# A change to a kernel

A Trainium2 kernel in raw Bass. Each change is traced through the code before it is run; then its result is given, and at the end why.

## The inputs

From the reference program:

~~~python
kernel_name = 'mk_seq_postln_d1_jaxref_r8_f17f9a'
_drawn_inputs = setup_inputs
def setup_inputs(seed: int=0):
    np.random.seed(seed)
    _w = jnp.asarray
    def _L0_attn_setup():
        import jax, jax.numpy as jnp
        import numpy as np
        H, KV, HD, HID = (32, 8, 128, 512)
        THETA, FACTOR, HI_FF, LO_FF, ORIG_MAX = (500000.0, 8.0, 4.0, 1.0, 1024)
        def _llama3_inv_freq():
            inv = 1.0 / THETA ** (np.arange(0, HD, 2, dtype=np.float64) / HD)
            wavelen = 2.0 * np.pi / inv
            low_wl = ORIG_MAX / LO_FF
            high_wl = ORIG_MAX / HI_FF
            smooth = (ORIG_MAX / wavelen - LO_FF) / (HI_FF - LO_FF)
            scaled = np.where(wavelen > low_wl, inv / FACTOR, inv)
            mid = (wavelen <= low_wl) & (wavelen >= high_wl)
            scaled = np.where(mid, (1 - smooth) * inv / FACTOR + smooth * inv, scaled)
            return scaled.astype(np.float32)
        def _rope_cos_sin(T):
            inv = _llama3_inv_freq()
            pos = np.arange(T, dtype=np.float32)
            freqs = pos[:, None] * inv[None, :]
            emb = np.concatenate([freqs, freqs], axis=-1)
            return (jnp.asarray(np.cos(emb)), jnp.asarray(np.sin(emb)))
        def _rotate_half(x):
            x1, x2 = jnp.split(x, 2, axis=-1)
            return jnp.concatenate([-x2, x1], axis=-1)
        key = jax.random.key(seed)
        ks = jax.random.split(key, 5)
        s = 1.0 / np.sqrt(HID)
        return {'x': jax.random.normal(ks[0], (1, 256, HID), jnp.float32), 'wq': jax.random.normal(ks[1], (HID, H * HD), jnp.float32) * s, 'wk': jax.random.normal(ks[2], (HID, KV * HD), jnp.float32) * s, 'wv': jax.random.normal(ks[3], (HID, KV * HD), jnp.float32) * s, 'wo': jax.random.normal(ks[4], (H * HD, HID), jnp.float32) * s}
    _L0_attn_in = _L0_attn_setup()
    def _L0_ffn_setup():
        import jax, jax.numpy as jnp
        import numpy as np
        RMS_EPS = 1e-05
        key = jax.random.key(seed)
        k1, k2, k3, k4 = jax.random.split(key, 4)
        B, S, H, I = (1, 256, 512, 1792)
        x = jax.random.normal(k1, (B, S, H), dtype=jnp.float32)
        ln_w = jnp.ones((H,), dtype=jnp.float32)
        gate_w = jax.random.normal(k2, (I, H), dtype=jnp.float32) * 0.02
        up_w = jax.random.normal(k3, (I, H), dtype=jnp.float32) * 0.02
        down_w = jax.random.normal(k4, (H, I), dtype=jnp.float32) * 0.02
        return {'x': x, 'ln_w': ln_w, 'gate_w': gate_w, 'up_w': up_w, 'down_w': down_w}
    _L0_ffn_in = _L0_ffn_setup()
    _d = {'L0_attn_x': _L0_attn_in['x'], 'L0_attn_wq': _L0_attn_in['wq'], 'L0_attn_wk': _L0_attn_in['wk'], 'L0_attn_wv': _L0_attn_in['wv'], 'L0_attn_wo': _L0_attn_in['wo'], 'L0_ffn_ln_w': _L0_ffn_in['ln_w'], 'L0_ffn_gate_w': _L0_ffn_in['gate_w'], 'L0_ffn_up_w': _L0_ffn_in['up_w'], 'L0_ffn_down_w': _L0_ffn_in['down_w']}
    _x0 = _d['L0_attn_x']
    _d['L0_attn_x'] = jax.random.normal(jax.random.fold_in(jax.random.key(seed), 1), (1, 1024, 512), dtype=_x0.dtype)
    del _x0
    return _d
def setup_inputs(seed=0):
    import zlib
    import numpy as np
    out = dict(_drawn_inputs(seed))
    spreads = {'L0_ffn_ln_w': (1.0, 0.2)}
    factors = {}
    for name, (base, spread) in spreads.items():
        noise = np.random.default_rng([zlib.crc32(name.encode()), seed]).standard_normal(out[name].shape)
        drawn = base * np.exp(spread * noise) if base else spread * noise
        out[name] = jnp.asarray(drawn.astype(out[name].dtype))
    for name, factor in factors.items():
        out[name] = (out[name] * factor).astype(out[name].dtype)
    return out
~~~

## The kernel

This version passes the check below. Parts that the changes do not touch are left out, as marked.

~~~python
from contextlib import ExitStack
import concourse.bass as bass
from concourse import mybir
F32 = mybir.dt.float32
F32R = mybir.dt.float32r
BF16 = mybir.dt.bfloat16
ALU = mybir.AluOpType
ACT = mybir.ActivationFunctionType
AX = mybir.AxisListType
P = 128
HEADS, KV_HEADS, HD = 32, 8, 128
T, HID, INTER = 1024, 512, 1792
REP = HEADS // KV_HEADS
NT = T // P
NC = HID // P
HALF = T // 2
HT = NT // 2
GROUPS = KV_HEADS
PAIRS = INTER // (2 * P)
# ... lines 20 to 43 left out
    def mark(self, name, kind):
        self.marks[name] = (kind, self.n[kind])
    def marked(self, name):
        return self.at(*self.marks[name])
    def add(self, kind, count=1):
# ... lines 49 to 53 left out
        for kind, per in self.PER.items():
            self.n[kind] += per * (iterations - 1)
        for name, (kind, local) in self.marks.items():
# ... lines 57 to 59 left out
def extras(j, i, last=False):
# ... lines 61 to 80 left out
def finished(j, i, last=False):
# ... lines 82 to 84 left out
def ropes_due(stage, j, i, last=False):
# ... lines 86 to 89 left out
    for ago in range(max(steps[stage] for steps in ROPE_STEPS.values()), -1, -1):
        for kind, half, head in projected(ago):
            if ROPE_STEPS[kind][stage] == ago:
                before = sum(len(projected(a)) for a in range(1, ago))
                due.append((kind, half, head, before, before + (len(projected(0)) if ago else 0)))
    return due
# ... lines 96 to 104 stand in the diff
    width = P * (i + 1)
# ... lines 106 to 119 stand in the diff
        def sem(name):
            return ctx.enter_context(nc.semaphore(name))
        y = sb("y", [NT, HID])
        xT_hi, xT_lo = sb("xT_hi", [NC, T], F32R), sb("xT_lo", [NC, T], F32R)
        PT_hi, PT_lo = sb("PT_hi", [12, HALF], F32R), sb("PT_lo", [12, HALF], F32R)
        Q_hi, Q_lo = sb("Q_hi", [2, T], F32R), sb("Q_lo", [2, T], F32R)
        K_hi, K_lo = sb("K_hi", [2, T], F32R), sb("K_lo", [2, T], F32R)
# ... lines 127 to 129 left out
        cos_sb, sin_sb = sb("cos_sb", [T]), sb("sin_sb", [T])
        wq_raw, wq_hi, wq_lo = sb("wq_raw", [NC, HD]), sb("wq_hi", [NC, HD], F32R), sb("wq_lo", [NC, HD], F32R)
        wkv_raw, wkv_hi, wkv_lo = sb("wkv_raw", [NC, HD]), sb("wkv_hi", [NC, HD], F32R), sb("wkv_lo", [NC, HD], F32R)
# ... lines 133 to 139 stand in the diff
        row_sum, row_rcp = sb("row_sum", [2, NT]), sb("row_rcp", [2, NT])
        ln_w_sb = sb("ln_w_sb", [NC])
        stats, mean_var, sum_sq = sb("stats", [NT, 6]), sb("mean_var", [NT, 2]), sb("sum_sq", [NT])
        spread, inv_spread = sb("spread", [NT]), sb("inv_spread", [NT])
        zero = sb("zero", [1])
        eps_ln, eps_rms = sb("eps_ln", [1]), sb("eps_rms", [1])
        def part(tensor, at, shape):
            size = shape[0] * shape[1]
            flat = tensor[:].rearrange("p a b -> p (a b)")[:, at:at + size]
            return flat.rearrange("p (a b) -> p a b", b=shape[1])
        gT = [part(t, 0, (NC, 2 * P)) for t in (PT_hi, PT_lo)]
        uT = [part(t, NC * 2 * P, (NC, 2 * P)) for t in (PT_hi, PT_lo)]
        dT = [part(t, NC * 4 * P, (2, HID)) for t in (PT_hi, PT_lo)]
# ... lines 153 to 159 stand in the diff
        xbank = [[S[:, c // 2, (c % 2) * HALF:(c % 2 + 1) * HALF] for c in range(NC)],
                 [TP[:, 0], TP[:, 1], ACC[:, 0], ACC[:, 1]]]
        def pt_views(dst, i, u, bank):
            blocks = min(4, i + 1 - 4 * u)
# ... lines 164 to 176 stand in the diff
        exp_done = sem("exp_done")
        tp_done = sem("tp_done")
        tp_hi_done = sem("tp_hi_done")
        tp_lo_done = sem("tp_lo_done")
        x_done = sem("x_done")
        copy_done = sem("copy_done")
        split_hi_done = sem("split_hi_done")
        split_done = sem("split_done")
        y_done = sem("y_done")
        y_free = sem("y_free")
# ... lines 187 to 195 left out
        inv_done = sem("inv_done")
        ln_done = sem("ln_done")
        sq_done = sem("sq_done")
        nx_done = sem("nx_done")
# ... lines 200 to 204 left out
        out_ready, out_done = sem("out_ready"), sem("out_done")
        eps_done = sem("eps_done")
# ... lines 207 to 227 stand in the diff
            def load_wo(h):
# ... lines 229 to 234 stand in the diff
                    if j == 1:
                        sp.wait_ge(wkv_done, g * 2 + 2)
                        sp.dma_start(wkv_raw[:], wk_v[:, :, bass.ds(g * HD + HD, HD)]).then_inc(wkv_in, 16)
                    if j == 2:
                        sp.wait_ge(wkv_done, g * 2 + 3)
                        sp.dma_start(wkv_raw[:], wv_v[:, :, bass.ds(g * HD + HD, HD)]).then_inc(wkv_in, 16)
                    load_wo(g * REP + j)
                    load_wq(g * REP + (j + 2))
            for h in range((GROUPS - 1) * REP + 1, HEADS):
# ... lines 244 to 263 stand in the diff
                sp.dma_start(out_v[:, t, :], y[:, t, :]).then_inc(out_done, 16)
            sp.wait_ge(out_done, 16 * NT)
        @block.gpsimd
        def _(pool):
# ... lines 268 to 278 left out
            def split(kind, raw, hi, lo, arrived, done):
                pool.wait_ge(arrived, n[kind] * 16 + 16)
                nc.gpsimd.tensor_tensor(hi, raw, zero[:, 0:1].to_broadcast([P, NC * HD]), ALU.add).then_inc(w_hi_done, 1)
                pool.wait_ge(w_hi_done, n["wq"] + n["wo"] + n["wkv"] + 1)
                nc.gpsimd.tensor_tensor(lo, raw, hi.bitcast(F32), ALU.subtract).then_inc(done, 1)
                n.add(kind)
            def flat(a):
# ... lines 286 to 293 stand in the diff
            def rope_cos(half):
                r, cols = n.n["rope"] % 2, slice(half * HALF, (half + 1) * HALF)
                pool.wait_ge(copy_done, n["copy"] + 1)
                if n.n["rope"] >= 2:
                    pool.wait_ge(rope_lo_done, n["rope"] - 1)
# ... lines 299 to 338 left out
            def start(units):
                for kind, half in units:
                    if kind in "qk":
                        rope_cos(half)
                        rope_add()
                        rope_low(*[half_of(a, 0, half) for a in ((Q_hi, Q_lo) if kind == "q" else (K_hi, K_lo))])
                    n.add("copy")
# ... lines 346 to 358 stand in the diff
                n.enter(g)
                k_slot = pool.snap((g + 1) % 2)
# ... lines 361 to 365 left out
            def act_low(u, unit_no):
                pool.wait_ge(act_hi_done, unit_no)
                half, i2 = divmod(u, 2)
# ... lines 369 to 377 stand in the diff
            def exponent(j, i):
                slot, at = n.n["tile"] % 2, n.n["tile"] % 4
                act_e.wait_ge(max_done, n["tile"] + 1)
                width = P * (i + 1)
                src, dst = S[:, slot, 0:width], probs[:, slot, 0:width]
                if width > 512:
                    src = S[:, slot].rearrange("p (a b) -> p a b", a=2)[:, :, 0:width // 2]
                    dst = dst.rearrange("p (a b) -> p a b", a=2)
                nc.scalar.activation(dst, src, ACT.Exp, bias=neg_max[:, at:at + 1],
                                     accum_out=row_sum[:, j % 2, i:i + 1]).then_inc(exp_done, 1)
                n.add("tile")
# ... lines 389 to 394 left out
            def rope_high(hi, ago=0):
                act_e.wait_ge(rope_sum_done, n["rope"] - ago)
                nc.scalar.activation(hi, rope_c[:, (n.n["rope"] - 1 - ago) % 2], ACT.Copy).then_inc(rope_hi_done, 1)
            def copy_out(kind, half, bank=0):
                act_e.wait_ge(x_done, n["x"] + 1)
                dst = qk_raw[:, n.n["rope"] % 2] if kind in "qk" else V_stage[:, half * HALF:(half + 1) * HALF]
                if kind in "qk" and n.n["rope"] >= 2:
                    act_e.wait_ge(rope_sum_done, n["rope"] - 1)
# ... lines 403 to 423 stand in the diff
                        K_hi[:, bass.ds(k_slot, 1), cols].rearrange("p a b -> p (a b)")
                    rope_high(hi, later)
            def xT_high(half, count, banks, scale=False):
                for c in range(NC):
# ... lines 428 to 442 stand in the diff
                for j, i in LOOP_STEPS:
                    step(j, i, k_slot)
# ... lines 445 to 451 stand in the diff
                act_e.wait_ge(var_done, (half + 1) * HT)
                cols = slice(half * HT, (half + 1) * HT)
                deviation(cols, mean_var[:, cols, 1], eps_ln, 1.0)
            def rms_deviation(half):
                for t in range(half * HT, (half + 1) * HT):
                    act_e.wait_ge(ln_done, t + 1)
                    if t >= 2:
                        act_e.wait_ge(sq_done, t - 1)
                    nc.scalar.activation(V_stage[:, t % 2 * HID:(t % 2 + 1) * HID], y[:, t, :], ACT.Square,
                                         accum_out=sum_sq[:, t:t + 1]).then_inc(sq_done, 1)
# ... lines 462 to 506 stand in the diff
            for t in range(NT):
                act_e.wait_ge(var_done, NT + t + 1)
                deviation(slice(t, t + 1), mean_var[:, t, 1:2], eps_ln, 1.0)
        @block.vector
        def _(dve):
# ... lines 512 to 531 left out
            def rope_sin(part, half, ago=0):
                r, cols, h = (n.n["rope"] - 1 - ago) % 2, slice(half * HALF, (half + 1) * HALF), HD // 2
                src, dst = (slice(h, P), slice(0, h)) if part == 0 else (slice(0, h), slice(h, P))
                if part == 0:
                    dve.wait_ge(copy_done, n["copy"])
                nc.vector.tensor_tensor(rope_s[dst, r], qk_raw[src, r], sin_sb[src, cols], ALU.mult).then_inc(rope_s_done, 1)
# ... lines 538 to 548 stand in the diff
            def reciprocals(head, half):
                rows = slice(half * HT, (half + 1) * HT)
                nc.vector.reciprocal(row_rcp[:, head % 2, rows], row_sum[:, head % 2, rows]).then_inc(rcp_done, 1)
                n.add("recip")
            def add_rows(t, head, tail=False):
                dve.wait_ge(y_done, n["y"] + 1)
                dve.wait_ge(rcp_done, n["recip"])
                nc.vector.scalar_tensor_tensor(out=y[:, t, :], in0=ACC[:, y_bank(t, tail)],
                                               scalar=row_rcp[:, head % 2, t:t + 1], in1=y[:, t, :],
                                               op0=ALU.mult, op1=ALU.add).then_inc(y_free, 1)
                n.add("y")
# ... lines 560 to 573 left out
            nc.vector.memset(eps_ln[:], LN_EPS).then_inc(eps_done, 1)
            for half in range(2):
# ... lines 576 to 592 stand in the diff
                    step(j, i)
# ... lines 594 to 609 stand in the diff
                    dve.wait_ge(act_lo_done, p * 4 + (u - 1))
                nc.vector.tensor_tensor(rope_s[:, u % 2], S[:, u % 2, HALF:2 * HALF], rope_c[:, u % 2],
                                        ALU.mult).then_inc(prod_done, 1)
            def down_add(p, t):
                dve.wait_ge(y_done, p * NT + (y_base + t + 1))
                nc.vector.tensor_tensor(y[:, t, :], ACC[:, t % 2], y[:, t, :], ALU.add).then_inc(y_free, 1)
# ... lines 616 to 627 stand in the diff
                n.add("stats")
                dve.wait_ge(stats_done, n["stats"])
                nc.vector.bn_aggr(mean_var[:, t, :], stats[:, t, :]).then_inc(var_done, 1)
            def inverses(turn, cols):
                dve.wait_ge(std_done, turn)
                nc.vector.reciprocal(inv_spread[:, cols], spread[:, cols]).then_inc(inv_done, 1)
                dve.wait_ge(inv_done, turn)
# ... lines 635 to 642 stand in the diff
                    cols = slice(half * HALF, (half + 1) * HALF)
                    nc.vector.scalar_tensor_tensor(out=xT_lo[:, c, cols], in0=xbank[half][c], scalar=ln_w_sb[:, c:c + 1],
                                                   in1=xT_hi[:, c, cols].bitcast(F32), op0=ALU.mult,
                                                   op1=ALU.subtract).then_inc(xt_lo_done, 1)
# ... lines 647 to 670 stand in the diff
            xT_low(0)
            for t in tiles[1]:
                variances(t, y_base)
            inverses(3, cols[1])
# ... lines 675 to 698 stand in the diff
            for t in range(NT):
                down_add(PAIRS - 1, t)
# ... lines 701 to 705 left out
        def _(pe):
# ... lines 707 to 729 left out
            def transposes(i, tile):
                pe.wait_ge(exp_done, n.at("tile", tile + 1))
                for u in range(tp_banks(i)):
                    bank = n.n["pt"] % 2
                    if n.n["pt"] >= 2:
                        pe.wait_ge(tp_lo_done, n["pt"] - 1)
                    for b in range(4 * u, min(4 * u + 4, i + 1)):
                        last = nc.tensor.transpose(TP[:, bank, (b % 4) * P:(b % 4 + 1) * P],
                                                   probs[:, tile % 2, b * P:(b + 1) * P], ident[:])
# ... lines 739 to 745 stand in the diff
                if begin == 0 and kind in "qkv":
                    if kind == "q":
                        pe.wait_ge(wq_done, n["wq"] + 1)
                    else:
                        pe.wait_ge(wkv_done, n["wkv"] + 1)
# ... lines 751 to 758 stand in the diff
                    if kind == "vt":
                        key = (half * HT + k) * P
                        last = nc.tensor.transpose(acc[:, k * P:(k + 1) * P], V_stage[:, key:key + P], ident[:])
                    if kind == "pv":
                        skip = max(0, k - HT * half) * P
                        row = HT * half + k
                        last = product(acc[:, skip:HALF], [v[:, k, :] for v in (V_hi, V_lo)],
                                       [p[:, row, skip:HALF] for p in (PT_hi, PT_lo)], k == 0, k == count - 1)
                if end < count:
                    return
                last.then_inc(x_done, 1)
                released = "copy" if kind in "qkv" else "split"
                n.add(released)
                n.mark(("bank", bank), released)
                if kind == "pv":
                    n.mark((kind, half), released)
                if kind in "qk":
                    n.add("rope")
                    n.mark((kind, half, head % 2), "rope")
                if half == 1 and kind in "qkv":
                    n.add("wq" if kind == "q" else "wkv")
            def rows(t, tail=False):
                if t % HT == 0:
# ... lines 782 to 791 stand in the diff
                n.add("wo", t == NT - 1)
# ... lines 793 to 802 left out
            def transpose_rows(src, half, banks):
                for c in range(NC):
                    for t in range(HT):
                        last = nc.tensor.transpose(banks[c][:, t * P:(t + 1) * P],
# ... lines 807 to 821 stand in the diff
            with pe.Fori(0, GROUPS - 1) as g:
# ... lines 823 to 825 left out
                    step(j, i, slots)
# ... lines 827 to 854 stand in the diff
                last.then_inc(gu_done, 1)
            def down(p, t):
                if t % HT == 0:
                    pe.wait_ge(act_lo_done, p * 4 + (2 + t // HT * 2))
                pe.wait_ge(y_free, p * NT + (y_base + t))
                cols = slice(t * P, (t + 1) * P)
                for i2 in range(2):
# ... lines 862 to 911 stand in the diff
    inv = 1.0 / theta ** (np.arange(0, HD, 2, dtype=np.float64) / HD)
    wavelen = 2.0 * np.pi / inv
# ... lines 914 to 919 left out
    scale = float(HD) ** -0.25
# ... lines 921 to 925 left out
def kernel(**inputs):
    import numpy as np
    import concourse.bacc as bacc
    from concourse.bass_utils import run_bass_kernel_spmd
# ... lines 930 to 936 stand in the diff
        args.append(nc.dram_tensor(name, a.shape, mybir.dt.from_np(a.dtype), kind="ExternalInput").ap())
    args.append(nc.dram_tensor("out_0_dram", (1, T, HID), F32, kind="ExternalOutput").ap())
# ... lines 939 to 941 left out
~~~

## The check

Each version is built for the chip and then run in the instruction-level simulator with its race detector on. The run must end, and the outputs must be finite and agree with the reference within bounds. A version can fail by a data race, a semaphore race, a deadlock, NaN or inf, wrong values, a read of memory that it has not written, or a refusal by the build. The simulator fills memory that was never written with NaN and refuses most reads of bytes that still belong to an earlier tile. The race detector takes semaphore waits and drains, with what follows from them, as order. Queue order serves between TensorE's matmuls and transposes, except in the row-tile case below; on another engine it does not order a compute instruction's write after an earlier compute instruction's read, whatever the distance. It also counts as data races, when nothing orders them, two engines on one PSUM bank and 32-partition quadrant, reads included; two matmuls from different row tiles of one tiling mode into one bank and quadrant; and two Pool instructions in which different Q7 cores both read or both write the same 16 partitions, the cores being counted from each operand's start partition. A wait on an engine's compute instruction covers its earlier compute instructions. Most reads of SBUF or PSUM bytes last written under another tensor's name are refused, padding included.

## Change 1, to the kernel above

~~~diff
--- before.py
+++ after.py
@@ -96,9 +96,11 @@
 FIRST_HEAD = [(0, i) for i in range(NT)]
 LOOP_STEPS = [(j, i) for j in range(1, REP + 1) for i in range(NT)]
 LAST_STEPS = [(j, i) for j in range(1, REP) for i in range(NT)]
-START = [("q", 0), ("k", 0), ("k", 1), ("v", 0), ("v", 1), ("q", 1)]
+START = [("q", 0), ("k", 0), ("q", 1), ("k", 1), ("v", 0), ("v", 1)]
 def y_bank(t, tail=False):
-    return t % 2 if tail and t >= 2 else 1
+    if not tail:
+        return 1
+    return 1 - t % 2 if t < HT else t % 2
 def tp_banks(i):
     return i // 4 + 1
 def score_chunks(i):
@@ -106,14 +108,17 @@
     if width <= 512:
         return [(0, 0, width)]
     return [(0, 0, width // 2), (512, width // 2, width // 2)]
-def layer_kernel(nc, x, wq, wk, wv, wo, ln_w, gate_w, up_w, down_w, cos_t, sin_t, out):
+def layer_kernel(nc, x, x_t, wq, wk, wv, wo, ln_w, gate_t, up_t, down_t, cos_t, sin_t, out):
     x_v = x.rearrange("b (i p) d -> p (b i) d", p=P)
     out_v = out.rearrange("b (i p) d -> p (b i) d", p=P)
     wq_v = wq.rearrange("(c p) n -> p c n", p=P)
     wk_v = wk.rearrange("(c p) n -> p c n", p=P)
     wv_v = wv.rearrange("(c p) n -> p c n", p=P)
     ln_w_v = ln_w.rearrange("(c p) -> p c", p=P)
-    down_v = down_w.rearrange("(n p) i -> p n i", p=P)
+    x_t_v = x_t.rearrange("(c p) t -> p c t", p=P)
+    gate_v = gate_t.rearrange("(c p) i -> p c i", p=P)
+    up_v = up_t.rearrange("(c p) i -> p c i", p=P)
+    down_v = down_t.rearrange("(n p) k -> p n k", p=P)
     with ExitStack() as ctx:
         def sb(name, shape, dt=F32):
             return ctx.enter_context(nc.sbuf_tensor(name, [P] + shape, dt))
@@ -133,7 +138,7 @@
         wo_raw, wo_hi, wo_lo = sb("wo_raw", [HID]), sb("wo_hi", [2, HID], F32R), sb("wo_lo", [2, HID], F32R)
         probs = sb("probs", [2, T])
         qk_raw, rope_c, rope_s = sb("qk_raw", [2, HALF]), sb("rope_c", [2, HALF]), sb("rope_s", [2, HALF])
-        gate_raw, up_raw = sb("gate_raw", [2, HID]), sb("up_raw", [2, HID])
+        gate_raw, up_raw = sb("gate_raw", [NC, 2 * P]), sb("up_raw", [NC, 2 * P])
         ident = sb("ident", [P])
         ident_bf, mask_bf = sb("ident_bf", [P], BF16), sb("mask_bf", [P], BF16)
         neg_max = sb("neg_max", [4])
@@ -153,7 +158,8 @@
         act = [part(t, NC * 4 * P + 2 * HID, (2, T)) for t in (PT_hi, PT_lo)]
         nx = [b[:, k * HID:(k + 1) * HID] for b in (cos_sb, sin_sb) for k in range(2)]
         nx += [qk_raw[:, 0], qk_raw[:, 1]] + [w[:].rearrange("p a b -> p (a b)") for w in (wq_raw, wkv_raw)]
-        down_raw = part(probs, 0, (NC, 2 * P))
+        down_raw = part(probs, 0, (2, HID))
+        xT_raw = part(y, 0, (NC, T))
         S = ctx.enter_context(nc.psum_tensor("S", [P, 2, T], F32))
         TP = ctx.enter_context(nc.psum_tensor("TP", [P, 2, HALF], F32))
         ACC = ctx.enter_context(nc.psum_tensor("ACC", [P, 2, HALF], F32))
@@ -164,13 +170,14 @@
             row = (0 if i < HT else HT) + 4 * u
             col = (i % HT) * P
             return dst[:, row:row + blocks, col:col + P], TP[:, bank, 0:blocks * P].rearrange("p (a b) -> p a b", b=P)
-        x_in = [sem("x_in0"), sem("x_in1")]
+        x_in, x_t_in = sem("x_in"), [sem(f"x_t_in{part}") for part in range(4)]
         cos_in, sin_in, ln_w_in = sem("cos_in"), sem("sin_in"), sem("ln_w_in")
         wq_in, wkv_in, wo_in = sem("wq_in"), sem("wkv_in"), sem("wo_in")
         gate_in, up_in, down_in = sem("gate_in"), sem("up_in"), sem("down_in")
         const_done = sem("const_done")
         w_hi_done = sem("w_hi_done")
         wq_done, wkv_done, wo_done = sem("wq_done"), sem("wkv_done"), sem("wo_done")
+        fw_hi_done, fw_lo_done = sem("fw_hi_done"), sem("fw_lo_done")
         xt_done, xt_hi_done, xt_lo_done = sem("xt_done"), sem("xt_hi_done"), sem("xt_lo_done")
         score_done = sem("score_done")
         max_done = sem("max_done")
@@ -207,21 +214,16 @@
         block = ctx.enter_context(nc.Block())
         @block.sync
         def _(sp):
-            for half in range(2):
-                rows = slice(half * HT, (half + 1) * HT)
-                sp.dma_start(y[:, rows, :], x_v[:, rows, :]).then_inc(x_in[half], 16)
-                if half == 0:
-                    sp.dma_start(wq_raw[:], wq_v[:, :, 0:HD]).then_inc(wq_in, 16)
+            sp.dma_start(wq_raw[:], wq_v[:, :, 0:HD]).then_inc(wq_in, 16)
+            for part_no in range(4):
+                chunks, cols = slice(part_no % 2 * 2, part_no % 2 * 2 + 2), slice(part_no // 2 * HALF, (part_no // 2 + 1) * HALF)
+                sp.dma_start(xT_raw[:, chunks, cols], x_t_v[:, chunks, cols]).then_inc(x_t_in[part_no], 16)
+                if part_no == 1:
                     sp.dma_start(wkv_raw[:], wk_v[:, :, 0:HD]).then_inc(wkv_in, 16)
             sp.dma_start(cos_sb[:], cos_t).then_inc(cos_in, 16)
             sp.dma_start(sin_sb[:], sin_t).then_inc(sin_in, 16)
             sp.wait_ge(wkv_done, 1)
             sp.dma_start(wkv_raw[:], wv_v[:, :, 0:HD]).then_inc(wkv_in, 16)
-            with nc.allow_non_contiguous_dma(reason="512 words, once"):
-                sp.dma_start(ln_w_sb[:], ln_w_v).then_inc(ln_w_in, 16)
-            sp.dma_start(wo_raw[:], wo[0:HD, :]).then_inc(wo_in, 16)
-            sp.dma_start(gate_raw[:], gate_w[0:2 * P, :].rearrange("(a p) k -> p a k", p=P)).then_inc(gate_in, 16)
-            sp.dma_start(up_raw[:], up_w[0:2 * P, :].rearrange("(a p) k -> p a k", p=P)).then_inc(up_in, 16)
             def load_wq(h):
                 sp.wait_ge(wq_done, h)
                 sp.dma_start(wq_raw[:], wq_v[:, :, bass.ds(h * HD, HD)]).then_inc(wq_in, 16)
@@ -229,6 +231,13 @@
                 sp.wait_ge(wo_done, h)
                 sp.dma_start(wo_raw[:], wo[bass.ds(h * HD, HD), :]).then_inc(wo_in, 16)
             load_wq(1)
+            sp.dma_start(wo_raw[:], wo[0:HD, :]).then_inc(wo_in, 16)
+            sp.wait_ge(xt_lo_done, 2 * NC)
+            sp.dma_start(y[:], x_v).then_inc(x_in, 16)
+            with nc.allow_non_contiguous_dma(reason="512 words, once"):
+                sp.dma_start(ln_w_sb[:], ln_w_v).then_inc(ln_w_in, 16)
+            sp.dma_start(gate_raw[:], gate_v[:, :, 0:2 * P]).then_inc(gate_in, 16)
+            sp.dma_start(up_raw[:], up_v[:, :, 0:2 * P]).then_inc(up_in, 16)
             load_wq(2)
             with sp.Fori(0, GROUPS - 1) as g:
                 for j in range(1, REP + 1):
@@ -244,20 +253,21 @@
                 load_wo(h)
                 if h + 2 < HEADS:
                     load_wq(h + 2)
-            tp_base = HEADS * 12
             def load_gate_up(p):
-                sp.wait_ge(tp_done, p * 6 + (tp_base - 2))
-                rows = bass.ds(p * 2 * P, 2 * P)
-                sp.dma_start(gate_raw[:], gate_w[rows, :].rearrange("(a p) k -> p a k", p=P)).then_inc(gate_in, 16)
-                sp.dma_start(up_raw[:], up_w[rows, :].rearrange("(a p) k -> p a k", p=P)).then_inc(up_in, 16)
+                sp.wait_ge(fw_lo_done, p * 3 - 1)
+                cols = bass.ds(p * 2 * P, 2 * P)
+                sp.dma_start(gate_raw[:], gate_v[:, :, cols]).then_inc(gate_in, 16)
+                sp.dma_start(up_raw[:], up_v[:, :, cols]).then_inc(up_in, 16)
             def load_down(p):
-                sp.wait_ge(tp_done, p * 6 + tp_base)
-                sp.dma_start(down_raw, down_v[:, :, bass.ds(p * 2 * P, 2 * P)]).then_inc(down_in, 16)
+                sp.dma_start(down_raw, down_v[:, bass.ds(p * 2, 2), :]).then_inc(down_in, 16)
+            sp.wait_ge(tp_done, HEADS * 12)
             load_down(0)
             load_gate_up(1)
             with sp.Fori(1, PAIRS - 1) as p:
+                sp.wait_ge(fw_lo_done, p * 3)
                 load_down(p)
                 load_gate_up(p + 1)
+            sp.wait_ge(fw_lo_done, (PAIRS - 1) * 3)
             load_down(PAIRS - 1)
             for t in range(NT):
                 sp.wait_ge(out_ready, t + 1)
@@ -286,8 +296,9 @@
                 return a[:].rearrange("p a b -> p (a b)")
             def split_wq():
                 split("wq", flat(wq_raw), flat(wq_hi), flat(wq_lo), wq_in, wq_done)
-            def split_wkv():
-                split("wkv", flat(wkv_raw), flat(wkv_hi), flat(wkv_lo), wkv_in, wkv_done)
+            def split_wkv(first=False):
+                hi, lo = (wo_hi[:, 1], wo_lo[:, 1]) if first else (flat(wkv_hi), flat(wkv_lo))
+                split("wkv", flat(wkv_raw), hi, lo, wkv_in, wkv_done)
             def split_wo():
                 slot = n.n["wo"] % 2
                 split("wo", wo_raw[:], wo_hi[:, slot], wo_lo[:, slot], wo_in, wo_done)
@@ -346,13 +357,12 @@
                     n.add("x")
             split_wq()
             split_wkv()
+            split_wkv(first=True)
             pool.wait_ge(cos_in, 16)
-            start(START[:3])
+            start(START[:2])
             pool.wait_ge(x_done, 3)
-            split_wkv()
-            start(START[3:])
-            pool.wait_ge(x_done, 6)
             split_wq()
+            start(START[2:])
             for j, i in FIRST_HEAD:
                 step(j, i, 0)
             with pool.Fori(0, GROUPS - 1) as g:
@@ -369,9 +379,22 @@
                 cols = slice(half * HALF, (half + 1) * HALF)
                 nc.gpsimd.tensor_tensor(act[1][:, i2, cols], rope_s[:, u % 2], act[0][:, i2, cols].bitcast(F32),
                                         ALU.subtract).then_inc(act_lo_done, 1)
-            with pool.Fori(0, PAIRS) as p:
+            def weight_low(number, raw, w):
+                pool.wait_ge(fw_hi_done, number + 1)
+                nc.gpsimd.tensor_tensor(w[1], raw, w[0].bitcast(F32), ALU.subtract).then_inc(fw_lo_done, 1)
+            def pair(p, last=False):
                 for u in range(4):
                     act_low(u, p * 4 + (u + 1))
+                    if u == 0:
+                        weight_low(p * 3 + 2, down_raw, dT)
+                if not last:
+                    weight_low(p * 3 + 3, gate_raw[:], gT)
+                    weight_low(p * 3 + 4, up_raw[:], uT)
+            weight_low(0, gate_raw[:], gT)
+            weight_low(1, up_raw[:], uT)
+            with pool.Fori(0, PAIRS - 1) as p:
+                pair(p)
+            pair(PAIRS - 1, last=True)
         @block.scalar
         def _(act_e):
             n = Tally()
@@ -403,21 +426,21 @@
                 nc.scalar.activation(dst, ACC[:, bank], ACT.Copy).then_inc(copy_done, 1)
                 n.add("rope", kind in "qk")
                 n.add("x")
-            def split_high(kind, half):
+            def split_high(kind, half, bank=0):
                 act_e.wait_ge(x_done, n["x"] + 1)
                 dst = O_hi[:, half * HALF:(half + 1) * HALF] if kind == "pv" else \
                     V_hi[:, half * HT:(half + 1) * HT, :].rearrange("p a b -> p (a b)")
-                nc.scalar.activation(dst, ACC[:, 0], ACT.Copy).then_inc(split_hi_done, 1)
+                nc.scalar.activation(dst, ACC[:, bank], ACT.Copy).then_inc(split_hi_done, 1)
                 n.add("x")
             def step(j, i, k_slot, last=False):
-                if not (last and (j, i) == LAST_STEPS[-1]):
-                    exponent(j + (i + 1) // NT, (i + 1) % NT)
                 for kind, half, head in finished(j, i, last):
                     if kind in "qkv":
                         copy_out(kind, half)
                     else:
                         split_high(kind, half)
                 tp_high(i)
+                if not (last and (j, i) == LAST_STEPS[-1]):
+                    exponent(j + (i + 1) // NT, (i + 1) % NT)
                 for kind, half, head, _, later in ropes_due("high", j, i, last):
                     cols = slice(half * HALF, (half + 1) * HALF)
                     hi = Q_hi[:, head % 2, cols] if kind == "q" else \
@@ -428,15 +451,25 @@
                     act_e.wait_ge(xt_done, count + c + 1)
                     nc.scalar.activation(xT_hi[:, c, half * HALF:(half + 1) * HALF], banks[c], ACT.Copy,
                                          scale=ln_w_sb[:, c:c + 1] if scale else 1.0).then_inc(xt_hi_done, 1)
-            xT_high(0, 0, xbank[1])
-            xT_high(1, NC, xbank[0])
+            for half in range(2):
+                for c in range(NC):
+                    if c % 2 == 0:
+                        act_e.wait_ge(x_t_in[half * 2 + c // 2], 16)
+                    cols = slice(half * HALF, (half + 1) * HALF)
+                    nc.scalar.activation(xT_hi[:, c, cols], xT_raw[:, c, cols], ACT.Copy).then_inc(xt_hi_done, 1)
+            def start_high(u, ago):
+                kind, half = START[u]
+                rope_high((Q_hi if kind == "q" else K_hi)[:, 0, half * HALF:(half + 1) * HALF], ago)
             for u, (kind, half) in enumerate(START):
+                if u in (2, 3):
+                    start_high(u - 2, 1)
                 copy_out(kind, half, u % 2)
-                if kind in "qk":
-                    rope_high((Q_hi if kind == "q" else K_hi)[:, 0, half * HALF:(half + 1) * HALF])
+            start_high(2, 1)
             exponent(0, 0)
             for j, i in FIRST_HEAD:
                 step(j, i, 0)
+                if i == 0:
+                    start_high(3, 1)
             with act_e.Fori(0, GROUPS - 1) as g:
                 n.enter(g)
                 k_slot = act_e.snap((g + 1) % 2)
@@ -445,7 +478,6 @@
             n.leave(GROUPS - 1)
             for j, i in LAST_STEPS:
                 step(j, i, 0, last=True)
-            split_high("pv", 1)
             def deviation(cols, squares, eps, scale):
                 nc.scalar.activation(spread[:, cols], squares, ACT.Sqrt, bias=eps[:], scale=scale).then_inc(std_done, 1)
             def layer_deviation(half):
@@ -462,45 +494,46 @@
                 act_e.wait_ge(sq_done, (half + 1) * HT)
                 cols = slice(half * HT, (half + 1) * HT)
                 deviation(cols, sum_sq[:, cols], eps_rms, 1.0 / HID)
-            tp_base = HEADS * 12
-            def weight_high(dst, v, parity):
-                act_e.wait_ge(tp_done, v + 1)
-                nc.scalar.activation(dst, TP[:, parity].rearrange("p (a b) -> p a b", b=P), ACT.Copy).then_inc(tp_hi_done, 1)
-            def gate_up_high(k, v0):
-                weight_high((gT, uT)[k // 2][0][:, :, k % 2 * P:(k % 2 + 1) * P], v0 + k, k % 2)
-            def down_high(i2, v0):
-                weight_high(dT[0][:, i2].rearrange("p (a b) -> p a b", b=P), v0 + i2, i2)
+            def weight_high(p, which):
+                raw, w = ((gate_raw[:], gT), (up_raw[:], uT), (down_raw, dT))[which]
+                act_e.wait_ge((gate_in, up_in, down_in)[which], p * 16 + 16)
+                nc.scalar.activation(w[0], raw, ACT.Copy).then_inc(fw_hi_done, 1)
             def activation(p, u):
                 half, i2 = divmod(u, 2)
                 act_e.wait_ge(gu_done, p * 4 + (u + 1))
                 nc.scalar.activation(rope_c[:, u % 2], S[:, u % 2, 0:HALF], ACT.Silu).then_inc(silu_done, 1)
                 act_e.wait_ge(prod_done, p * 4 + (u + 1))
                 nc.scalar.activation(act[0][:, i2, half * HALF:(half + 1) * HALF], rope_s[:, u % 2], ACT.Copy).then_inc(act_hi_done, 1)
-            def pair(p, last=False):
+            def pair(p, first=False, last=False):
                 for u in range(4):
                     activation(p, u)
-                    if u in (1, 2):
-                        down_high(u - 1, p * 6 + (tp_base + 4))
-                for k in range(0 if last else 4):
-                    gate_up_high(k, p * 6 + (tp_base + 6))
+                    if u == 0:
+                        if first:
+                            xT_high(1, NC, xbank[1], scale=True)
+                        else:
+                            act_e.wait_ge(y_done, p * NT + y_base)
+                        weight_high(p, 2)
+                if not last:
+                    weight_high(p + 1, 0)
+                    weight_high(p + 1, 1)
+            def rms_rows(half):
+                act_e.wait_ge(inv_done, 2 * half + 2)
+                for t in range(half * HT, (half + 1) * HT):
+                    nc.scalar.activation(nx[t], y[:, t, :], ACT.Copy, scale=inv_spread[:, t:t + 1]).then_inc(nx_done, 1)
+            y_base = HEADS * NT
             act_e.wait_ge(eps_done, 1)
             layer_deviation(0)
-            gate_up_high(0, tp_base)
-            gate_up_high(1, tp_base)
+            split_high("pv", 1, bank=1)
+            weight_high(0, 0)
             rms_deviation(0)
-            gate_up_high(2, tp_base)
-            gate_up_high(3, tp_base)
-            xT_high(0, 2 * NC, xbank[0], scale=True)
+            rms_rows(0)
+            weight_high(0, 1)
+            act_e.wait_ge(ln_w_in, 16)
+            xT_high(0, 0, xbank[0], scale=True)
             layer_deviation(1)
             rms_deviation(1)
-            activation(0, 0)
-            xT_high(1, 3 * NC, xbank[1], scale=True)
-            for u in range(1, 4):
-                activation(0, u)
-                if u < 3:
-                    down_high(u - 1, tp_base + 4)
-            for k in range(4):
-                gate_up_high(k, tp_base + 6)
+            rms_rows(1)
+            pair(0, first=True)
             with act_e.Fori(1, PAIRS - 1) as p:
                 pair(p)
             pair(PAIRS - 1, last=True)
@@ -538,11 +571,11 @@
             def copied(kind):
                 n.add("copy")
                 n.add("rope", kind in "qk")
-            def split_low(kind, half, head):
+            def split_low(kind, half, head, bank=0):
                 dve.wait_ge(split_hi_done, n["split"] + 1)
                 hi, lo = [a[:, half * HALF:(half + 1) * HALF] for a in (O_hi, O_lo)] if kind == "pv" else \
                     [a[:, half * HT:(half + 1) * HT, :].rearrange("p a b -> p (a b)") for a in (V_hi, V_lo)]
-                nc.vector.tensor_tensor(lo, ACC[:, 0], hi.bitcast(F32), ALU.subtract).then_inc(split_done, 1)
+                nc.vector.tensor_tensor(lo, ACC[:, bank], hi.bitcast(F32), ALU.subtract).then_inc(split_done, 1)
                 n.add("split")
                 if kind == "pv":
                     reciprocals(head, half)
@@ -576,17 +609,19 @@
                 for c in range(NC):
                     dve.wait_ge(xt_hi_done, half * NC + c + 1)
                     cols = slice(half * HALF, (half + 1) * HALF)
-                    nc.vector.tensor_tensor(xT_lo[:, c, cols], xbank[1 - half][c], xT_hi[:, c, cols].bitcast(F32), ALU.subtract).then_inc(xt_lo_done, 1)
+                    nc.vector.tensor_tensor(xT_lo[:, c, cols], xT_raw[:, c, cols], xT_hi[:, c, cols].bitcast(F32), ALU.subtract).then_inc(xt_lo_done, 1)
             dve.wait_ge(sin_in, 16)
             for kind, half in START:
                 copied(kind)
                 if kind in "qk":
                     rope_sin(0, half)
                     rope_sin(1, half)
+            dve.wait_ge(copy_done, n["copy"])
             nc.vector.memset(eps_rms[:], RMS_EPS).then_inc(y_free, 1)
             maximum(0)
             for j, i in FIRST_HEAD:
                 step(j, i)
+            dve.wait_ge(x_in, 16)
             with dve.Fori(0, GROUPS - 1) as g:
                 n.enter(g)
                 for j, i in LOOP_STEPS:
@@ -594,16 +629,6 @@
             n.leave(GROUPS - 1)
             for j, i in LAST_STEPS:
                 step(j, i, last=True)
-            tp_base = HEADS * 12
-            def weight_low(w, v, parity):
-                hi, lo = w
-                dve.wait_ge(tp_hi_done, v + 1)
-                nc.vector.tensor_tensor(lo, TP[:, parity].rearrange("p (a b) -> p a b", b=P), hi.bitcast(F32),
-                                        ALU.subtract).then_inc(tp_lo_done, 1)
-            def gate_up_low(k, v0):
-                weight_low([a[:, :, k % 2 * P:(k % 2 + 1) * P] for a in (gT, uT)[k // 2]], v0 + k, k % 2)
-            def down_low(i2, v0):
-                weight_low([a[:, i2].rearrange("p (a b) -> p a b", b=P) for a in dT], v0 + i2, i2)
             def product(p, u, first=False):
                 dve.wait_ge(silu_done, p * 4 + (u + 1))
                 if u >= 2 or not first:
@@ -616,12 +641,8 @@
             def pair(p):
                 for u in range(4):
                     product(p, u)
-                    if u in (1, 2):
-                        down_low(u - 1, p * 6 + (tp_base + 4))
                 for t in range(NT):
                     down_add(p, t)
-                    if t < 4:
-                        gate_up_low(t, p * 6 + (tp_base + 6))
             def variances(t, rows_done):
                 dve.wait_ge(y_free, rows_done + 1)
                 nc.vector.bn_stats(stats[:, t, :], y[:, t, :]).then_inc(stats_done, 1)
@@ -635,8 +656,6 @@
             def layer_norm(t):
                 return nc.vector.tensor_scalar(y[:, t, :], y[:, t, :], mean_var[:, t, 0:1], inv_spread[:, t:t + 1],
                                                ALU.subtract, ALU.mult)
-            def rms_norm(t):
-                nc.vector.tensor_scalar(nx[t], y[:, t, :], inv_spread[:, t:t + 1], None, ALU.mult).then_inc(nx_done, 1)
             def xT_low(half):
                 for c in range(NC):
                     dve.wait_ge(xt_hi_done, (2 + half) * NC + c + 1)
@@ -647,24 +666,17 @@
             tiles = [range(HT), range(HT, NT)]
             cols = [slice(0, HT), slice(HT, NT)]
             dve.wait_ge(ln_w_in, 16)
-            add_rows(0, REP - 1, tail=True)
-            split_low("pv", 1, REP - 1)
-            for t in range(1, HT):
+            for t in tiles[0]:
                 add_rows(t, REP - 1, tail=True)
             for t in tiles[0]:
                 variances(t, n["y"])
+            split_low("pv", 1, REP - 1, bank=1)
             inverses(1, cols[0])
             for t in tiles[0]:
                 layer_norm(t).then_inc(ln_done, 1)
-            gate_up_low(0, tp_base)
-            gate_up_low(1, tp_base)
             for t in (4, 5):
                 add_rows(t, REP - 1, tail=True)
             inverses(2, cols[0])
-            for t in tiles[0]:
-                rms_norm(t)
-            gate_up_low(2, tp_base)
-            gate_up_low(3, tp_base)
             for t in (6, 7):
                 add_rows(t, REP - 1, tail=True)
             y_base = n["y"]
@@ -675,24 +687,16 @@
             for t in tiles[1]:
                 layer_norm(t).then_inc(ln_done, 1)
             inverses(4, cols[1])
-            for t in tiles[1]:
-                rms_norm(t)
             product(0, 0, first=True)
             xT_low(1)
             for u in range(1, 4):
                 product(0, u, first=True)
-                if u < 3:
-                    down_low(u - 1, tp_base + 4)
             for t in range(NT):
                 down_add(0, t)
-                if t < 4:
-                    gate_up_low(t, tp_base + 6)
             with dve.Fori(1, PAIRS - 1) as p:
                 pair(p)
             for u in range(4):
                 product(PAIRS - 1, u)
-                if u in (1, 2):
-                    down_low(u - 1, (PAIRS - 1) * 6 + (tp_base + 4))
             def finish(t):
                 inverses(5 + t, slice(t, t + 1))
                 layer_norm(t).then_inc(out_ready, 1)
@@ -739,7 +743,7 @@
                     last.then_inc(tp_done, 1)
                     n.add("pt")
                 n.mark(("pt", i), "pt")
-            def other(kind, half, head, begin, end, bank=0):
+            def other(kind, half, head, begin, end, bank=0, start=False):
                 acc, count = ACC[:, bank], products(kind, half)
                 if begin == 0 and ("bank", bank) in n.marks:
                     pe.wait_ge(copy_done if n.marks["bank", bank][0] == "copy" else split_done, n.marked(("bank", bank)))
@@ -751,8 +755,12 @@
                 if begin == 0 and kind == "pv":
                     pe.wait_ge(tp_lo_done, n.marked(("pt", HT * (half + 1) - 1)))
                 for k in range(begin, end):
+                    if start and kind == "q":
+                        pe.wait_ge(xt_lo_done, half * NC + k + 1)
                     if kind in "qkv":
                         w = (wq_hi, wq_lo) if kind == "q" else (wkv_hi, wkv_lo)
+                        if start and kind == "v":
+                            w = [a[:, 1].rearrange("p (c n) -> p c n", n=HD) for a in (wo_hi, wo_lo)]
                         cols = slice(half * HALF, (half + 1) * HALF)
                         last = product(acc, [a[:, k, :] for a in w], [a[:, k, cols] for a in (xT_hi, xT_lo)],
                                        k == 0, k == count - 1)
@@ -782,10 +790,9 @@
                     pe.wait_ge(split_done, n.marked(("pv", t // HT)))
                 pe.wait_ge(wo_done, n["wo"] + 1)
                 bank = y_bank(t, tail)
-                if tail and t == 2:
-                    pe.wait_ge(split_done, n.marked(("pv", 1)))
-                else:
-                    pe.wait_ge(y_free, n["y"] + (0 if tail and t > 2 else 1))
+                if not (tail and t in (1, 5)):
+                    before = 2 if tail and t not in (0, HT) else 1
+                    pe.wait_ge(y_free, n["y"] + (2 - before))
                 cols, slot = slice(t * P, (t + 1) * P), n.n["wo"] % 2
                 product(ACC[:, bank], (O_hi[:, cols], O_lo[:, cols]), (wo_hi[:, slot], wo_lo[:, slot]), True, True).then_inc(y_done, 1)
                 n.add("y")
@@ -807,15 +814,10 @@
                                                    src(half * HT + t)[:, c * P:(c + 1) * P], ident[:])
                     last.then_inc(xt_done, 1)
             pe.wait_ge(const_done, 7)
-            for half in range(2):
-                pe.wait_ge(x_in[half], 16)
-                transpose_rows(lambda t: y[:, t, :], half, xbank[1 - half])
-            pe.wait_ge(xt_lo_done, NC)
             for u, (kind, half) in enumerate(START):
-                if u == 2:
-                    n.mark(("q", 0, 0), "rope")
-                    pe.wait_ge(xt_lo_done, 2 * NC)
-                other(kind, half, 0, 0, NC, bank=u % 2)
+                other(kind, half, 0, 0, NC, bank=u % 2, start=True)
+                if kind == "k":
+                    n.mark(("q", half, 0), "rope")
             scores(0, 0, 0)
             for j, i in FIRST_HEAD:
                 step(j, i, (0, 0))
@@ -827,28 +829,14 @@
             n.leave(GROUPS - 1)
             for j, i in LAST_STEPS:
                 step(j, i, ((GROUPS - 1) % 2, 0), last=True)
-            tp_base = HEADS * 12
-            def weight_transposes(bank, blocks, v):
-                pe.wait_ge(tp_lo_done, v - 1)
-                for b, block in enumerate(blocks):
-                    last = nc.tensor.transpose(TP[:, bank, b * P:(b + 1) * P], block, ident[:])
-                last.then_inc(tp_done, 1)
-            def gate_up_transposes(p, k, v0):
-                if k == 0:
-                    pe.wait_ge(gate_in, p * 16 + 16)
-                if k == 2:
-                    pe.wait_ge(up_in, p * 16 + 16)
-                raw = (gate_raw, up_raw)[k // 2]
-                weight_transposes(k % 2, [raw[:, k % 2, c * P:(c + 1) * P] for c in range(NC)], v0 + k)
-            def down_transposes(p, i2, v0):
-                pe.wait_ge(down_in, p * 16 + 16)
-                weight_transposes(i2, [down_raw[:, c, i2 * P:(i2 + 1) * P] for c in range(NC)], v0 + i2)
             def gate_up(p, u, first=False):
                 half, i2 = divmod(u, 2)
                 if u >= 2 or not first:
                     pe.wait_ge(prod_done, p * 4 + (u - 1))
                 cols, rows = slice(half * HALF, (half + 1) * HALF), slice(i2 * P, (i2 + 1) * P)
                 for bank, w in enumerate((gT, uT)):
+                    if u == 0:
+                        pe.wait_ge(fw_lo_done, p * 3 + (1 + bank))
                     for c in range(NC):
                         last = product(S[:, u % 2, bank * HALF:(bank + 1) * HALF], [a[:, c, rows] for a in w],
                                        [a[:, c, cols] for a in (xT_hi, xT_lo)], c == 0, c == NC - 1)
@@ -862,50 +850,36 @@
                     last = product(ACC[:, t % 2], [a[:, i2, cols] for a in act], [a[:, i2, :] for a in dT],
                                    i2 == 0, i2 == 1)
                 last.then_inc(y_done, 1)
-            def downs(p, last=False):
-                pe.wait_ge(tp_lo_done, p * 6 + (tp_base + 6))
+            def pair(p):
+                for u in range(4):
+                    gate_up(p, u)
+                downs(p)
+            def downs(p):
+                pe.wait_ge(fw_lo_done, p * 3 + 3)
                 for t in range(NT):
                     down(p, t)
-                    if t < 4 and not last:
-                        gate_up_transposes(p + 1, t, p * 6 + (tp_base + 6))
-            def pair(p, last=False):
-                pe.wait_ge(tp_lo_done, p * 6 + (tp_base + 4))
-                for u in range(4):
-                    gate_up(p, u)
-                    if u in (1, 2):
-                        down_transposes(p, u - 1, p * 6 + (tp_base + 4))
-                downs(p, last)
-            rows(0, tail=True)
-            other("pv", 1, REP - 1, 0, NT)
-            for t in range(1, HT):
+            for t in range(HT):
                 rows(t, tail=True)
-            gate_up_transposes(0, 0, tp_base)
-            gate_up_transposes(0, 1, tp_base)
-            for t in (4, 5):
-                rows(t, tail=True)
-            gate_up_transposes(0, 2, tp_base)
-            gate_up_transposes(0, 3, tp_base)
-            for t in (6, 7):
+            pe.wait_ge(y_free, n["y"])
+            other("pv", 1, REP - 1, 0, NT, bank=1)
+            for t in range(HT, NT):
                 rows(t, tail=True)
             y_base = n["y"]
             pe.wait_ge(nx_done, HT)
             transpose_rows(lambda t: nx[t], 0, xbank[0])
             pe.wait_ge(xt_lo_done, 3 * NC)
-            pe.wait_ge(tp_lo_done, tp_base + 4)
             gate_up(0, 0, first=True)
             pe.wait_ge(nx_done, NT)
             pe.wait_ge(y_free, y_base + 1)
             transpose_rows(lambda t: nx[t], 1, xbank[1])
             gate_up(0, 1, first=True)
             pe.wait_ge(xt_lo_done, 4 * NC)
-            down_transposes(0, 0, tp_base + 4)
             gate_up(0, 2, first=True)
-            down_transposes(0, 1, tp_base + 4)
             gate_up(0, 3, first=True)
             downs(0)
             with pe.Fori(1, PAIRS - 1) as p:
                 pair(p)
-            pair(PAIRS - 1, last=True)
+            pair(PAIRS - 1)
 def rope_tables():
     import numpy as np
     theta, factor, hi_ff, lo_ff, orig_max = 500000.0, 8.0, 4.0, 1.0, 1024
@@ -930,7 +904,12 @@
     nc = bacc.Bacc("TRN2", target_bir_lowering=False, num_devices=1)
     arrays, args = {}, []
     for name in _INS:
-        arrays[f"in_{name}_dram"] = np.ascontiguousarray(inputs[name])
+        if "ffn" not in name or name.endswith("ln_w"):
+            arrays[f"in_{name}_dram"] = np.ascontiguousarray(inputs[name])
+        else:
+            arrays[f"in_{name}_t_dram"] = np.ascontiguousarray(np.asarray(inputs[name]).T)
+        if name == "L0_attn_x":
+            arrays[f"in_{name}_t_dram"] = np.ascontiguousarray(np.asarray(inputs[name])[0].T)
     for name, table in zip(("cos", "sin"), rope_tables()):
         arrays[f"in_{name}_dram"] = table
     for name, a in arrays.items():
~~~

### Trace

1. Hunks in order.
   - START is reordered; `y_bank` tail now alternates ACC banks.
   - Host-transposed `x_t`, `gate_t`, `up_t`, `down_t`; raw weight shapes [NC, 256]; `down_raw` is (2, HID) in `probs`; `xT_raw` aliases `y`.
   - Semaphores `x_in`, `x_t_in[4]`, `fw_hi_done`, `fw_lo_done`.
   - SP: load order, and waits on `fw_lo_done`.
   - Pool: the first V split goes into `wo_hi/lo[:,1]`; `weight_low` is new.
   - ACT: x split from SBUF, `start_high` lag, step reorder, `weight_high`, `rms_rows`.
   - DVE: transposed-weight lows and `rms_norm` removed.
   - PE: transposes removed, new tail order and waits.
   - Host: transposed arrays.

2. x load. Parts 0..3 carry chunks 0-1 and 2-3 of half 0, then of half 1. ACT at c even waits `x_t_in[half*2 + c//2]` for 16, one semaphore per DMA. `xT_raw` is `part(y, 0, (NC, T))`: 4096 words, equal to NT*HID, and under the tensor name `y`. DVE lows wait `xt_hi_done` half*NC+c+1, which follows ACT's wait on the part. The reload `sp.dma_start(y[:], x_v)` waits `xt_lo_done` 2*NC = 8, so all DVE reads have ended, and ACT's reads precede them. DVE waits `x_in` 16 before the loop's `add_rows`. Could FIRST_HEAD already touch y? Rows of head 0 belong to steps j=1 onward, with the projections of the step table; the table is left out. The wait sits before the loop, where LOOP_STEPS j starts at 1. Consistent.

3. PE start. For START index 0 (q,0), `xt_lo_done` k+1 = 1..4; index 1 (k,0) follows in queue with 4 already seen; index 2 (q,1) waits 5..8; k1, v0, v1 then need no more. `wq_done` 1 for q0 and again for q1, since "wq" is added when half == 1. For k: `wkv_done` n+1 = 1; after (k,1) n becomes 1, and v waits 2. Banks u%2: bank 0 q0, q1, v0; bank 1 k0, k1, v1. Each reuse waits `copy_done` at the mark, the total of copies: q0 -> 1, q1 -> 3, and so on. Good.

4. Marks. "k" at half 0 marks ("q",0,0) with rope 2; at half 1 marks ("q",1,0) with rope 4. Each covers q and k of that half, so `scores(0,0,0)` sees both.

5. Pool splits: wq, k, v(first), then `start(START[:2])`, `x_done` 3, wq for head 1, rest. Does overwriting `wq_hi` wait for q1's matmuls? `x_done` 3 is q1. Second `wkv` split writes `wo_hi[:,1]`, 512 words = NC*HD, so K's `wkv_hi` is untouched. `w_hi_done` waits on n sums: 0+1, 2, 3; correct. SP loads v raw at `wkv_done` 1, after the k split. Is slot 1 of wo overwritten by head 1's split before v reads it? The first wo split goes to slot 0; head 1's split comes in the loop region. Its wait is left out; earlier code needed `y_done` for slot reuse. V's matmuls are x_done 5 and 6, and in `start(START[2:])` rope_cos of k1 waits `copy_done` only up to copy 4. The step code between adds "x" and waits on unseen lines; PE is in order, and a pool wait on any score or rope event of head 1 (x_done past 6) covers V. Loop projections for head 1 begin in FIRST_HEAD and their ropes run on Pool with `copy_done` above 6, so Pool meets copies past 6 before wo slot 1, provided the slot 1 split follows. Closes on that.
   Similarly the next `wkv` split into `wkv_hi` comes inside the loop, after K's matmuls.

6. ACT start. u=0 copy q0, u=1 copy k0, then `start_high(0,1)` before u=2: `rope_high` waits `rope_sum_done` n-1 = 2-1 = 1 with c slot (2-1-1)%2 = 0. Before u=3: n=3, waits 2, slot 1. After the loop: START[2], n=4, waits 3, slot 0. After step i=0: START[3], n should be 4, waits 4-1 = 3, slot (4-1-1)%2 = 0. That matches unit 3, not unit 4, unless a rope was added. Is this a fault? Units: q0=1, k0=2, q1=3, k1=4. At u=3, before copy: n=3 after q1, `start_high(1,1)` waits 2. Right. After the loop n=4, `start_high(2,1)` waits 3, slot 0. Then `start_high(3,1)` with n=4 would read q1's slot for K. It is correct only if `step(0,0)` adds one rope, by copying out a head 1 q half.

7. Does `finished(0,0)` give one? In `step`, `for kind, half, head in finished(j, i, last)` copies "qkv" units out. With `ago=1` written specially for i == 0 the step at (0,0) plausibly finishes q0 of head 1, giving n=5, wait 4, slot (5-1-1)%2 = 1, which is unit 4's slot. The Pool counter for a fifth rope uses slot 0 after `rope_lo_done` 3 (n-1 with n=4). The tables within lines 57-89 are left out. `copy_out` of unit 5 waits `rope_sum_done` 3. PE's score on K half 1 waits the mark for rope 4, needed from i=4, so no cycle. The lag is consistent with `LOOP_STEPS` counts; it rests on the unseen table.

8. ACT copy order. `copy_out` at n>=2 waits `rope_sum_done` n-1: u=2 waits 1, which needs Pool and DVE of unit 1 only. `rope_cos` waits `rope_lo_done` for slot reuse: unit 3 needs the low and so the high of unit 1, issued before u=2. Closes. Pool `rope_low(u)` waits for rope_high u: Pool's unit 4 (k1) low waits for ACT's `start_high(3,1)` after step(0,0); meanwhile ACT's step(0,0) needs tp_high(0), exponent(0,1), scores and, if a copy, `x_done` 7 and `rope_sum_done` 3: none needs unit 4's low. PE for that copy needs `wq_done` 2, split on Pool before START[2:]. No cycle.
   `tp_high` before `exponent` in the step: tp(i) needs exp of tile i, already issued. Fine.

9. DVE adds `dve.wait_ge(copy_done, n["copy"])` before `maximum(0)`; the y_free increment from `memset(eps_rms)` thus follows the copies, so ACC is free.

10. Tail. At entry y_free counts n["y"]+1 when prior rows are done (one memset). t=0: bank 1, waits n+1. t=1: bank 0, no wait; bank 0 was last used by `other` earlier ((pv,0) split). `rows(0)` waits `split_done` for pv half 0, covering it. t=2: before=2, waits n+0 with n two higher, so row 0 is added: bank 1 free. t=3: row 1 added. Then `y_free` n = all but row 3 added: n["y"] counts four rows; memset makes it rows through 2. pv half 1 goes to bank 1, last used by t=2. Good. t=4: t%2=0, bank 0, wait n+1, row 3 done. t=5: bank 1, no y_free wait; `rows(4)` has waited `split_done` for ("pv",1), and DVE's split_low reads bank 1 after ACT's high. Good. t=6: bank 0, waits n: row 4 added. t=7: row 5. Then gate_up uses S; xbank[0] is S.

11. DVE order: add 0..3, variances `y_free` n["y"]+1, split_low pv bank 1, inverses. ACT: `layer_deviation(0)` first, then `split_high("pv",1,bank=1)`. DVE's variances precede split_low, so ACT's var wait is met; split_low waits the high. No cycle. PE's row 4 needs row 3 only. `reciprocals` inside split_low precede add_rows(4).

12. `rms_rows(0)` waits `inv_done` 2: DVE inverses(1), norms, add 4 and 5, inverses(2). Add 4, 5 depend on split_low. fine. ACT y reads then need the norms, covered by ln_done. `nx` includes cos_sb, sin_sb, qk_raw, wq_raw, wkv_raw. Their last readers, Pool and DVE, ended before the last head's scores; inv_done implies y_done, hence scores.

13. FFN. `weight_high(0,0)` writes gT[0] in PT_hi offset 0 before rms. gT is 1024 words: PT rows 0-1, half 0's and uT rows 2-3. PV half 0 reads rows 0-3 and PV half 1 reads row HT*half+k = 4..11. ACT's gate write follows split_high(pv,1), so all PT reads ended. dT occupies 2048..3071, rows 4-5; act 3072..5119. Pool lows follow fw_hi. Good. ACT numbering: gate, up, down = 0,1,2 per pair. Pool down low p*3+2, gate p*3+3, up p*3+4: orders match, and each wait is number+1.

14. Reuse. Next gate high (pair p+1) follows `activation(p,3)`, whose gu_done p*4+4 means PE ended reading gT and uT. dT for p waits `y_done` p*NT+y_base, all downs of p-1. Pool lows have the same through fw_hi. act hi overwrites: activation(p,0) writes act[0][:,0,half 0] while downs of p-1 may still read it. The `y_done` wait is after activation u == 0. PE `gate_up(p)` is issued after `downs(p-1)`, so gu_done p*4+1 covers earlier PE work. Closes. SP load_gate_up(p+1) waits fw_lo 3p+2; load_down(p) waits 3p, after down p-1's low.

15. PSUM: xbank[1] is TP and ACC. PE transposes half 1 after `y_free` y_base+1 and nx_done 8; TP's last low by DVE precedes PV. DVE xT_low(1) and PE gu 2 waits `xt_lo_done` 16. With xT counts now: start lows 8, half 0 → 12 = 3*NC, half 1 → 16. `xt_done` starts at 0: xT_high(0,0), xT_high(1,NC). `xt_hi_done` 8 + 4 + 4. Downs on ACC wait y_free and `act_lo_done`. ACC's read by xT_low is covered by 4*NC on PE. ACT's pair(0): activation 0, xT_high(1), then weight_high(0,2): `down_in` 16; SP waits tp_done HEADS*12 then overwrites `probs`, whose readers are PE transposes, ended. fine.

16. Forecast. The riskiest new access is K's high part in `start_high(3,1)`, closed by the extra rope counted in `copy_out` if step (0,0) finishes a projection; next is wo slot 1 as V's store. No printed line breaks; a pass is expected, with residual risk in the left-out tables.

Verdict before the run: it passes the check (chance of passing: 72 in 100).

### Result

The version passed the check.

## Why change 1 passed

A near version deadlocked:

~~~text
DeadlockException: Deadlock detected!
simulate(): machine quiescent with 23 timeline(s) still parked — deadlock:
  core 0 I-1541: parked on SemWait { wait: SyncWait { sync_type: semaphore, id: 121, ant_name: Some("xt_done"), wait_mode: sem_ge_imm, wait_value: Some(9), wait_reg: None }, receive_overhead_ns: 8 }
  core 0 I-2680: parked on SemWait { wait: SyncWait { sync_type: semaphore, id: 122, ant_name: Some("xt_hi_done"), wait_mode: sem_ge_imm, wait_value: Some(9), wait_reg: None }, receive_overhead_ns: 7 }
[cut]
~~~

From that version to this one:

~~~diff
--- before.py
+++ after.py
@@ -510,5 +510,5 @@
                     if u == 0:
                         if first:
-                            xT_high(1, 3 * NC, xbank[1], scale=True)
+                            xT_high(1, NC, xbank[1], scale=True)
                         else:
                             act_e.wait_ge(y_done, p * NT + y_base)
@@ -530,5 +530,5 @@
             weight_high(0, 1)
             act_e.wait_ge(ln_w_in, 16)
-            xT_high(0, 2 * NC, xbank[0], scale=True)
+            xT_high(0, 0, xbank[0], scale=True)
             layer_deviation(1)
             rms_deviation(1)
~~~

The count that the near version got wrong was the base of `xt_done`. Its increments come only from `transpose_rows`, one per chunk. The change deletes the two start calls that transposed `y`, so eight increments disappear. Two calls on `nx` remain, giving 1..4 for half 0 and 5..8 for half 1. `xT_high` waits `count + c + 1`, so the passing bases `xT_high(0, 0, ...)` and `xT_high(1, NC, ...)` give waits 1..4 and 5..8, which exactly match.

`xt_hi_done` and `xt_lo_done` still get eight increments at the start, from the ACT copies and DVE subtractions on `xT_raw`. So DVE's `(2 + half) * NC + c + 1` and PE's `3 * NC` and `4 * NC` rightly stay as they were.

The near version kept `2 * NC`. Its first ACT wait on `xt_done` was for 9, which the message shows parked; the total can never pass 8. The `xt_hi_done` 9 wait is likely DVE's `xT_low(0)`, starved by that ACT wait. PE's `xt_lo_done` 12 would follow, but the cut message does not show it. The rule, from the code: a wait value must not exceed the increments that can arrive without that wait being passed. Before the change the start transposes supplied the missing eight.

On a chip. No chip run of this version is shown, and a pass in the simulator leaves that open.

The trace in hindsight. The forecast was right. Step 15 decided it: it recounted `xt_done` from 0 and set it against `xT_high(0,0)` and `xT_high(1,NC)`, while keeping `xt_lo_done` at 12 and 16. The near version failed at exactly that count.

One sentence of step 11 is too narrow: "PE's row 4 needs row 3 only" holds for `y_free`, but `rows(4)` also waits `split_done` for ("pv", 1), as step 10 says. That split depends on DVE's `split_low` and ACT's `split_high`, neither of which waits on row 4, so the order still closes and the forecast is unaffected.

Steps 5, 7 and 8 rested on left-out lines: the `finished` table, the step bodies and the wait before wo slot 1 is split again. In step 7 the fifth rope from step (0,0) was inferred. The pass makes that reading, and slot 1 as V's temporary store, consistent with the run without printing their lines. Step 16 named those as riskiest and did not name the `xt_done` base.

To carry over. When a change deletes some of a semaphore's increments, recount every later wait on that semaphore from zero. Do it separately for each semaphore of the chain: here `xt_done` lost eight increments while `xt_hi_done` and `xt_lo_done` kept theirs.
